# A change to a kernel

A Trainium2 kernel in raw Bass. Each change is traced through the code before it is run; then its result is given, and at the end why.

## The inputs

The reference program's inputs, by name, type and shape:

~~~text
L0_attn_a_x: float32 [2, 1024, 128]
L0_attn_a_ln1_w: float32 [128]
L0_attn_a_ln2_w: float32 [128]
L0_attn_a_w_in: float32 [256, 128]
L0_attn_a_w_gate: float32 [256, 128]
L0_attn_a_a_param: float32 [256]
L0_attn_a_w_a: float32 [256, 256]
L0_attn_a_w_out: float32 [128, 256]
L0_attn_a_w_mlp_gate: float32 [512, 128]
L0_attn_a_w_mlp_up: float32 [512, 128]
L0_attn_a_w_mlp_down: float32 [128, 512]
L0_attn_b_Wq: float32 [128, 128]
L0_attn_b_Wk: float32 [128, 128]
L0_attn_b_Wv: float32 [128, 128]
L0_attn_b_rel_bias_table: float32 [511, 16]
L0_attn_b_ln_gamma: float32 [128]
L0_attn_b_ln_beta: float32 [128]
L0_ffn_wi: float32 [512, 128]
L0_ffn_bi: float32 [512]
L0_ffn_wo: float32 [128, 512]
L0_ffn_bo: float32 [128]
L0_ffn_lora_A: float32 [8, 16, 128]
L0_ffn_lora_B: float32 [8, 512, 16]
L0_ffn_gate_w: float32 [8, 128]
L0_ffn_gate_b: float32 [8]
~~~

## The kernel

This version passes the check below. Parts that the changes do not touch are left out, as marked.

~~~python
import numpy as np
import concourse.bass as bass
from concourse import mybir
from contextlib import ExitStack
FP32 = mybir.dt.float32
BF16 = mybir.dt.bfloat16
ALU = mybir.AluOpType
ACT = mybir.ActivationFunctionType
AXX = mybir.AxisListType.X
P = 128
NB = 2
S = 1024
NT = S // P
HALF = S // 2
TH = NT // 2
BLOCKS = [(b, h) for b in range(NB) for h in range(2)]
REC = 2
FC = 4
NE, RANK = 8, 16
UW = P + NE
NH, HD = 16, 8
GH = 4
GW = GH * HD
NG = NH // GH
GROUPS = NB * NG
BUFS = 3
NPART = 3
STACK = NPART * NPART * HD
DEPTH = STACK + NPART
VW = 32
BIASW = 512
LAST = 510
# ... lines 33 to 39 stand in the diff
NORM_AT = {nb: i for i, nb in enumerate(NORMS)}
FLIPPED_AT = {nb: i for i, nb in enumerate(x for x in NORMS if x[0] != N_OUT)}
QK_BESIDE = 3
def logits_jobs(f, b):
    return [(f"T{f}.{b}.{h}", "act") for h in range(2)] + [(f"U{f}.{b}.{j}", "dve") for j in range(4)]
def ffn_order(f):
    jobs = []
    for q in range(len(BLOCKS) + 1):
        if q < 4:
            b, h = BLOCKS[q]
            jobs += [(f"X{f}.{b}.{h}.{k}", "act") for k in range(2)]
            if (f, q) == (1, 1):
                jobs += logits_jobs(f, 1)
            jobs += [(f"HA{f}.{b}.{h}.{c}", "act") for c in range(FC)]
        if f == 0 and q == QK_BESIDE:
            jobs += q_and_k(0)
        if q >= 1:
            jobs.append(("O%d.%d.%d" % (f, *BLOCKS[q - 1]), "act"))
        if q < 4:
            jobs += [(f"HB{f}.{b}.{h}.{c}", "dve") for c in range(FC)]
        if q >= 1:
            jobs.append(("R%d.%d.%d" % (f, *BLOCKS[q - 1]), "dve"))
        if (f, q) == (0, 0):
            jobs += logits_jobs(f, 1)
    return jobs
def q_and_k(b):
# ... lines 66 to 82 stand in the diff
        return [(f"Tmlp.{n}.{h}", "act") for h in range(2)]
    if stage == "logits":
        return logits_jobs(0, n)
    b, h = BLOCKS[n]
    if stage == "up":
        return [(f"{kind}.{b}.{h}.{c}", "dve") for c in range(FC) for kind in ("MG", "MU")]
    return [(f"MD.{b}.{h}", "act") if stage == "down" else (f"Rmlp.{b}.{h}", "dve")]
def dense_order():
    jobs = [job for stage, n in MIXER_PLAN for job in stage_jobs(stage, n)]
    return jobs + ffn_order(0) + values(0) + q_and_k(1) + values(1) + logits_jobs(1, 0) + ffn_order(1)
def assign_banks(order):
    bank, held, turn, turns = {}, set(), 0, list(range(8))
    for name, _ in order:
        if name == FIRST_BESIDE_RING:
            turn, turns = 0, [4, 5, 6, 7]
        if name in IN_LAST_GROUP:
            bank[name] = IN_LAST_GROUP[name]
            turn, turns = 0, [0, 1, 4, 5, 6, 7, 2, 3]
        elif name.startswith("HB"):
            bank[name] = bank["HA" + name[2:]]
            held.discard(bank[name])
        else:
            while turns[turn % len(turns)] in held:
                turn += 1
            bank[name] = turns[turn % len(turns)]
            turn += 1
            if name.startswith("HA"):
                held.add(bank[name])
    return bank
FIRST_BESIDE_RING = "O0.1.1"
IN_LAST_GROUP = {"T1.0.0": 0, "T1.0.1": 1, "U1.0.0": 2, "U1.0.1": 3, "U1.0.2": 0, "U1.0.3": 1, "X1.0.0.0": 2, "X1.0.0.1": 3,
                 **{f"{x}1.0.0.{c}": c if c < 2 else c + 2 for x in ("HA", "HB") for c in range(FC)},
                 "X1.0.1.0": 6, "X1.0.1.1": 7, "T1.1.0": 2, "T1.1.1": 3, "U1.1.0": 6, "U1.1.1": 7, "U1.1.2": 2, "U1.1.3": 3}
JOBS = dense_order()
BANK = assign_banks(JOBS)
INDEX = {name: i for i, (name, _) in enumerate(JOBS)}
LAST_IN_RING = [[n for n, _ in JOBS[:INDEX[FIRST_BESIDE_RING]] if BANK[n] == k][-1] for k in range(4)]
EMPTYING = {name: (c, sum(x[1] == c for x in JOBS[: i + 1])) for i, (name, c) in enumerate(JOBS)}
BEFORE = {name: ([None] + [n for n, _ in JOBS[:i] if BANK[n] == BANK[name]])[-1] for i, (name, _) in enumerate(JOBS)}
STEPS = 2 * NT
# ... lines 123 to 126 left out
AFTER_NEXT = [("max", 2, 0), ("turn", 1, 0)] + [("max", 2, k) for k in range(1, EARLY)]
# ... lines 128 to 131 left out
TURN_BEFORE, QK_BEFORE, V_BEFORE, CS_BEFORE = 12, (14, 16, 18, 20), (22, 24), 27
BIAS_AT = RING.index(("bias", 0, 0))
RING_BEFORE_LAST = [item for item in RING if item[1] < 2]
RING_LAST = [item for item in RING if item[1] < 1]
TURN_STEP, LOGITS_STEP, X_STEP = 4, 5, 10
def ring_of(left):
    return (RING_LAST, RING_BEFORE_LAST, RING)[min(left, 2)]
def ring_needs(items, k):
    kind, d, _ = items[k]
    made_from = {"turn": ("max", d, MAXES - 1), "bias_turn": ("bias", d, 0)}.get(kind)
    return max(k - 1, items.index(made_from) + 1) if made_from in items else k - 1
def build(nc, x_in, out, w, tab):
    ctx = ExitStack()
    with ctx:
        def sb(name, shape, dt=FP32):
            return ctx.enter_context(nc.sbuf_tensor(name, shape, dt))
        def sem(name):
            return ctx.enter_context(nc.semaphore(name))
        w_inT = sb("w_inT", [P, REC * P])
        w_gateT = sb("w_gateT", [P, REC * P])
        w_aT = sb("w_aT", [P, REC, REC * P])
        w_outT = sb("w_outT", [P, REC, P])
        mgT = sb("mgT", [P, FC * P])
        muT = sb("muT", [P, FC * P])
        mdT = sb("mdT", [P, FC, P])
        a_param = sb("a_param", [P, REC])
        ln1_w = sb("ln1_w", [P, 1])
        ln2_w = sb("ln2_w", [P, 1])
        wiT = sb("wiT", [P, FC * P])
        bi = sb("bi", [P, FC])
        woT = sb("woT", [P, FC, P])
        bo = sb("bo", [P, 1])
        bo2 = sb("bo2", [P, 1])
        agT = sb("agT", [P, UW])
        bT = sb("bT", [P, FC * P])
        gate_b = sb("gate_b", [P, NE])
        wqkvT = sb("wqkvT", [P, 3, P])
        gamma = sb("gamma", [P, P])
        beta = sb("beta", [P, P])
        t_last = sb("t_last", [P, GROUPS * GH])
# ... lines 172 to 178 stand in the diff
        x0 = sb("x0", [P, NB, NT, P])
        x = sb("x", [P, NB, NT, P])
        z = sb("z", [P, NB, NT, P])
        x1 = sb("x1", [P, NB, NT, P])
        nt = sb("nt", [P, NB, NT, P])
        v_all = x1[:].rearrange("p b t c -> p (b t c)").rearrange("p (g t c) -> p g t c", g=GROUPS, t=NT)
        o_tok = z[:].rearrange("p b t c -> p (b t c)").rearrange("p (g t c) -> p g t c", g=GROUPS, t=NT)
        stats = sb("stats", [P, NB, NT, 6])
        mv = sb("mv", [P, NB, NT, 2])
        veps = sb("veps", [P, NB, 2, 2 * TH])
        rstd = sb("rstd", [P, NB, 2, 2 * TH])
        msq = sb("msq", [P, NB, NT])
        hT = sb("hT", [P, NB, S])
        oT = sb("oT", [P, NB, S])
        DENSE = 11 * S
        TAIL = 8 * S
        arena = sb("arena", [P, NB * DENSE + TAIL])
        def carve(start, *shapes):
            tiles_ = []
            for shape in shapes:
                size = 1
                for n in shape:
                    size *= n
                flat = arena[:, start:start + size]
                axes = " ".join(f"a{i}" for i in range(len(shape)))
                tiles_.append(flat.rearrange(f"p ({axes}) -> p {axes}", **{f"a{i}": n for i, n in enumerate(shape)}) if len(shape) > 1 else flat)
                start += size
            return tiles_
        rec, mlp, moe = [], [], []
        for b in range(NB):
            rec.append(carve(b * DENSE, *[[REC, S]] * 5))
            mlp.append(carve(b * DENSE, [2, HALF], [2, HALF], [FC, S]))
            um, h0, h1, sum0, sum1, umT = carve(b * DENSE, [2, NT, P], [FC, HALF], [2, HALF], [FC, HALF], [FC, HALF], [2, S])
            if b == 0:
                def chunks(tile):
                    return tile[:].rearrange("p b t c -> p (b t c)").rearrange("p (c t) -> p c t", c=FC)
                h0, sum0 = chunks(x0), chunks(x1)
            moe.append([h0, h1, (sum0, sum1), um, umT])
        remains, part_words = [2, S], [2 * NPART * S // 2]
        q_words, rest_0, words_0 = carve(0, [BUFS * GH * S // 2], remains, part_words)
        rest_1, words_1, pvT, biasT, vpg = carve(DENSE, remains, part_words, [S], [BIASW], [BUFS, NT, GH, VW])
# ... lines 220 to 223 left out
        qs = q_words.bitcast(BF16).rearrange("p (n h t) -> p n h t", n=BUFS, h=GH)
        k_words, bias_raw = carve(NB * DENSE, [BUFS * GH * S // 2], [GH, BIASW])
        ks = k_words.bitcast(BF16).rearrange("p (n h t) -> p n h t", n=BUFS, h=GH)
        lg, ls, ls2, ex, key, pick0, pick1, pickd = (sb(n, [P, NB, NT, NE]) for n in
# ... lines 228 to 230 left out
        negmax = sb("negmax", [P, BUFS, GH * NT])
# ... lines 232 to 236 left out
        scratch = nc.dram_tensor("qk_scratch", (2, NPART, NB * P, S), BF16, kind="Internal").ap()
# ... lines 238 to 244 left out
        w_rec, w_mlp, w_ffn, w_att, bo2_ready, k_ones = (sem(n) for n in ("w_rec", "w_mlp", "w_ffn", "w_att", "bo2_ready", "k_ones"))
        zeroed, consts, v_ones = sem("zeroed"), sem("consts"), sem("v_ones")
        x_loaded = [sem(f"x_loaded{b}") for b in range(NB)]
        z_ready, stored = sem("z_ready"), sem("stored")
# ... lines 249 to 257 left out
        products_loaded = [[sem(f"products_loaded{n}{h}") for h in range(GH)] for n in range(BUFS)]
# ... lines 259 to 281 left out
        def _(sp):
# ... lines 283 to 288 left out
            for dst, src in ((agT[:], w["agT"]), (gate_b[:], w["gate_b"].broadcast_to([P, NE])), (wiT[:], w["wiT"]),
                             (bT[:], w["bT"]), (woT[:], rows_of(w["woT"]))):
                sp.dma_start(dst, src).then_inc(w_ffn, 16)
            for dst, src in ((wqkvT[:], rows_of(w["wqkvT"])), (gamma[:], w["gamma"].broadcast_to([P, P])),
                             (beta[:], w["beta"].broadcast_to([P, P])), (t_last[:], w["t_last"].broadcast_to([P, GROUPS * GH]))):
# ... lines 294 to 301 left out
            def load_products(G, buf):
                for h in range(GH):
                    head = bass.ds(G * GW + h * HD, HD)
                    for i in range(NPART):
                        rows = slice(i * NPART * HD, (i + 1) * NPART * HD)
                        sp.dma_start(qs[rows, buf, h, :], scratch[0, i, head, :].unsqueeze(0).broadcast_to([NPART, HD, S])).then_inc(products_loaded[buf][h], 16)
                        sp.dma_start(ks[rows, buf, h, :], scratch[1, :, head, :]).then_inc(products_loaded[buf][h], 16)
            def load_negmax(G, buf):
                sp.wait_ge(negmax_split, at(G, negmax_split, 1))
                for i in range(NPART):
                    sp.dma_start(qs[STACK + i:STACK + i + 1, buf, :, :].rearrange("o h (t q) -> o (h t) q", q=P),
                                 nm_part[:, i, :]).then_inc(negmax_loaded, 16)
            def load_bias(G):
                sp.dma_start(bias_raw, bass.AP(tensor=tab.tensor, offset=G * (GH * tab.shape[1]),
                                               ap=[[1, P], [tab.shape[1], GH], [1, BIASW]])).then_inc(bias_loaded, 16)
            def round_(G, n, left):
                if left >= 2:
                    sp.wait_ge(scores_filled, at(G, scores_filled, FIRST * GH))
                    load_products(G + 2, (n + 2) % BUFS)
                    sp.wait_ge(varying_ready, at(G, varying_ready, 2))
                    load_bias(G + 2)
                if left >= 1:
                    load_negmax(G + 1, (n + 1) % BUFS)
            load_bias(0)
            sp.wait_ge(k_ones, 1)
            store_parts(0)
            load_products(0, 0)
            load_products(1, 1)
            store_parts(1)
            sp.wait_ge(varying_ready, 1)
            load_bias(1)
            load_negmax(0, 0)
            with sp.Fori(0, (GROUPS - 2) // BUFS) as i:
                for n in range(BUFS):
                    round_(i * BUFS + n, n, 2)
            for G in range(GROUPS - 2, GROUPS):
                round_(G, G % BUFS, GROUPS - 1 - G)
            for b, h in BLOCKS:
                sp.wait_ge(*emptied(f"R1.{b}.{h}"))
                sp.dma_start(x_tiles(out, b)[:, h * TH:(h + 1) * TH, :], x[:, b, h * TH:(h + 1) * TH, :]).then_inc(stored, 16)
            sp.wait_ge(stored, len(BLOCKS) * 16)
        @block.gpsimd
        def _(pool):
            pool.dma_start(x0[:, 1], x_tiles(x_in, 1)).then_inc(x_loaded[1], 16)
            pool.memset(ident[:], 0.0).then_inc(zeroed, 1)
# ... lines 347 to 353 stand in the diff
            pool.affine_select(out=ident[:], in_=ident[:], compare_op=ALU.not_equal, fill=1.0, base=0,
                               pattern=[[-1, P]], channel_multiplier=1).then_inc(consts, 1)
            pool.wait_ge(consts, N_CONSTS)
            def rstds(n, b):
                for h in range(2):
                    pool.wait_ge(stats_ready, 2 * NORM_AT[n, b] + h + 1)
                    width = 2 * TH if n == N_REC else TH
                    pool.tensor_tensor(rstd[:, b, h, 0:width], veps[:, b, h, 0:width], neghalf[:, 0:width], ALU.pow).then_inc(rstd_ready, 1)
            for b in range(NB):
                rstds(N_REC, b)
            for b in range(NB):
                pool.wait_ge(rstd_ready, 2 * NORM_AT[N_REC, b] + 2)
                for t in range(NT):
# ... lines 367 to 372 stand in the diff
                pool.tensor_tensor(x[:, b], x0[:, b], x1[:, b], ALU.add).then_inc(x_summed, 1)
            for n in (N_FFN0, N_ATTN):
                for b in range(NB):
                    rstds(n, b)
            def v_copy(G, buf):
                pool.tensor_copy(vpg[:, buf, :, :, 0:HD], v_all[:, bass.ds(G, 1), :, :].rearrange("p o t (h d) -> p (o t) h d", d=HD)).then_inc(v_ready, 1)
            pool.wait_ge(w_att, 16 * 4)
            for h in range(2):
                pool.wait_ge(rstd_ready, 2 * NORM_AT[N_ATTN, 1] + h + 1)
                for t in range(h * TH, (h + 1) * TH):
                    last = pool.tensor_scalar(nt[:, 1, t, :], x[:, 1, t, :], mv[:, 1, t, 0:1], rstd[:, 1, h, t % TH:t % TH + 1],
                                              ALU.subtract, ALU.mult)
                last.then_inc(norm_ready, 1)
            for k in range(4):
                which, h = k // 2, k % 2
                pool.wait_ge(qk_mid, 4 + k + 1)
                pool.tensor_tensor(qk_part[1][:, which, 2, h * HALF:(h + 1) * HALF], qk_rest[1][:, which, h * HALF:(h + 1) * HALF],
                                   qk_part[1][:, which, 1, h * HALF:(h + 1) * HALF], ALU.subtract).then_inc(qk_low, 1)
            for b in range(NB):
                pool.wait_ge(norm_ready, 2 * FLIPPED_AT[N_ATTN, b] + 2)
                pool.tensor_tensor(x[:, b], x[:, b], beta[:].unsqueeze(1).broadcast_to([P, NT, P]), ALU.add).then_inc(x_beta, 1)
            pool.wait_ge(*emptied("R0.1.1"))
            pool.memset(vpg, 0.0).then_inc(zeroed, 1)
            pool.wait_ge(zeroed, 2)
            pool.memset(vpg[:, :, :, :, HD:HD + 1], 1.0).then_inc(v_ones, 1)
            pool.wait_ge(v_ones, 1)
            def vary(G):
                pool.tensor_tensor(varying, bias_raw[:, :, ::-1], t_last[:, bass.ds(G * GH, GH)].unsqueeze(2).broadcast_to([P, GH, BIASW]),
                                   ALU.subtract).then_inc(varying_ready, 1)
            pool.wait_ge(*emptied("V.1.1"))
            v_copy(0, 0)
            v_copy(1, 1)
            for b in range(NB):
                pool.wait_ge(qk_stored[b], 64)
            pool.wait_ge(bias_loaded, 16)
            vary(0)
            def round_(G, n, left):
                pool.wait_ge(ring_filled, at(G, ring_filled, BIAS_AT + 1))
                pool.wait_ge(bias_loaded, at(G, bias_loaded, 32))
                pool.tensor_tensor(pause[:], neghalf[:], neghalf[:], ALU.add)
                vary(G + 1)
                if left >= 2:
                    v_copy(G + 2, (n + 2) % BUFS)
                pool.drain()
            with pool.Fori(0, (GROUPS - 2) // BUFS) as i:
                for n in range(BUFS):
                    round_(i * BUFS + n, n, 2)
            round_(GROUPS - 2, (GROUPS - 2) % BUFS, 1)
# ... lines 421 to 424 left out
        def _(act):
            for dst, src in ((ln1_w[:], w["ln1_w"]), (a_param[:], w["a_param"]), (ln2_w[:], w["ln2_w"]), (bi[:], w["bi"]), (bo[:], w["bo"])):
                act.dma_start(dst, src).then_inc(w_small, 16)
            def take(name, dst, func=ACT.Identity, signal=None, **kw):
                act.wait_ge(filled, INDEX[name] + 1)
                act.activation(dst, banks[:, BANK[name], :], func, **kw).then_inc(signal or act_emptied, 1)
            def half(tile, h):
                return tile[:, h * HALF:(h + 1) * HALF]
            def ffn(f):
                for q in range(len(BLOCKS) + 1):
# ... lines 435 to 438 left out
                        for c in range(FC):
                            expand_chunk(f, q, c)
                    if f == 0 and q == QK_BESIDE:
                        q_and_k(0)
                    if q >= 1:
                        b, h = BLOCKS[q - 1]
                        take(f"O{f}.{b}.{h}", half(oT[:, b], h), bias=bo2[:])
                    if (f, q) == (0, 0):
                        turn_norm(f, 1)
                    if (f, q) in ((0, 0), (1, 1)):
                        route(f, 1)
            def turn_norm(f, b):
                for h in range(2):
                    take(f"T{f}.{b}.{h}", half(hT[:, b], h))
            def route(f, b):
                act.wait_ge(logits_ready, NB * f + b + 1)
                act.activation(ex[:, b], ls[:, b], ACT.Exp).then_inc(exps_ready, 1)
                act.wait_ge(second_ready, NB * f + b + 1)
                act.activation(e2[:, b], m2[:, b], ACT.Exp).then_inc(exp2_ready, 1)
            def expand_x(f, q):
                b, h = BLOCKS[q]
                for k in range(2):
                    take(f"X{f}.{b}.{h}.{k}", half(moe[b][4][:, k, :], h))
            def expand_chunk(f, q, c):
                b, h = BLOCKS[q]
                if h:
                    act.wait_ge(h_ready, (f * len(BLOCKS) + q - 1) * FC + c + 1)
                take(f"HA{f}.{b}.{h}.{c}", moe[b][0][:, c, :], ACT.Relu, bias=bi[:, c:c + 1])
            def part_of(b, k, i):
                return half(qk_part[b][:, k // 2, i, :], k % 2)
            def mid(b, k):
                act.wait_ge(*emptied(f"QK.{b}.{k // 2}.{k % 2}"))
                act.activation(part_of(b, k, 1), half(qk_rest[b][:, k // 2, :], k % 2), ACT.Copy).then_inc(qk_mid, 1)
            def q_and_k(b):
                for h in range(2):
                    take(f"Tatt.{b}.{h}", half(hT[:, b], h))
                for k in range(4):
                    take(f"QK.{b}.{k // 2}.{k % 2}", part_of(b, k, 0), ACT.Copy, signal=qk_high)
                    if k:
                        mid(b, k - 1)
# ... lines 479 to 491 stand in the diff
                for h in range(2):
                    for c in range(REC):
                        take(f"G.{b}.{h}.{c}", half(gT[:, c, :], h), ACT.Sigmoid)
                for c in range(REC):
                    act.wait_ge(one_minus_sq, REC * b + c + 1)
                    act.activation(sT[:, c, :], sT[:, c, :], ACT.Sqrt, bias=tiny[:]).then_inc(root_ready, 1)
            def gates(q):
                b, h = BLOCKS[q]
                sg = mlp[b][0]
                for c in range(FC):
                    k = h * FC + c
                    if k >= 2:
# ... lines 504 to 510 stand in the diff
                        take(f"WO.{n}.{h}", half(oT[:, n], h))
                elif stage == "turn":
                    for h in range(2):
                        take(f"Tmlp.{n}.{h}", half(hT[:, n], h), scale=ln2_w[:])
                elif stage == "up":
                    gates(n)
                elif stage == "down":
                    b, h = BLOCKS[n]
# ... lines 519 to 525 stand in the diff
            q_and_k(1)
            def take_pv(G, q):
                act.wait_ge(pv_done, at(G, pv_done, NT * (q + 1)))
                act.activation(half(pvT, q), pv_bank, ACT.Copy).then_inc(pv_out, 1)
            def step(G, g, s):
                if s >= 2 or not (isinstance(G, int) and G == 0):
                    act.wait_ge(pv_done, at(G, pv_done, s - 1))
                for h in range(GH):
                    n = s * GH + h
                    act.wait_ge(scores_filled, at(G, scores_filled, n + 1))
                    act.activation(probs[s % 2][:, h, :], score_bank(g, n), ACT.Exp, scale=SCALE).then_inc(exp_done, 1)
                    if h == GH - 2 and s == 0 and not (isinstance(G, int) and G == 0):
                        take_pv(G - 1, 1)
                    if h == GH - 2 and s == NT:
                        act.wait_ge(ring_filled, at(G, ring_filled, 0))
                        take_pv(G, 0)
            def round_(G, n):
                for s in range(FIRST, STEPS):
                    step(G, n, s)
                for s in range(FIRST):
                    step(G + 1, n + 1, s)
            for s in range(FIRST):
                step(0, 0, s)
            with act.Fori(0, (GROUPS - 2) // BUFS) as i:
                for n in range(BUFS):
                    round_(i * BUFS + n, n)
            round_(GROUPS - 2, GROUPS - 2)
            for s in range(FIRST, STEPS):
                step(GROUPS - 1, GROUPS - 1, s)
                if s == TURN_STEP:
                    turn_norm(1, 0)
                if s == X_STEP:
                    route(1, 0)
                    expand_x(1, 0)
            take_pv(GROUPS - 1, 1)
            for c in range(FC):
                expand_chunk(1, 0, c)
            ffn(1)
        @block.vector
        def _(dve):
            def bank(name, width=HALF):
# ... lines 567 to 575 left out
            def stats_half(n, b, src, h):
# ... lines 577 to 588 left out
                elif n == N_REC:
# ... lines 590 to 610 left out
            def per_tile(v):
                return v.unsqueeze(2).broadcast_to([P, NT, NE])
            ranks = rank_of[:].unsqueeze(1).broadcast_to([P, NT, NE])
# ... lines 614 to 622 left out
            def route(f, b):
                for j in range(NT // 2):
                    wait_filled(f"U{f}.{b}.{j}")
                    u = bank(f"U{f}.{b}.{j}", 2 * UW).rearrange("p (t c) -> p t c", c=UW)
                    dve.tensor_tensor(lg[:, b, 2 * j:2 * j + 2, :], u[:, :, P:UW], gate_b[:].unsqueeze(1).broadcast_to([P, 2, NE]), ALU.add)
# ... lines 628 to 644 left out
                for j in range(NT // 2):
                    u = bank(f"U{f}.{b}.{j}", 2 * UW).rearrange("p (t c) -> p t c", c=UW)[:, :, 0:P].rearrange("p t (e r) -> p t e r", r=RANK)
                    for k, pick in enumerate((pick0, pickd)):
                        last = dve.tensor_tensor(um[:, k, 2 * j:2 * j + 2, :].rearrange("p t (e r) -> p t e r", r=RANK), u,
                                                 pick[:, b, 2 * j:2 * j + 2, :].unsqueeze(3).broadcast_to([P, 2, NE, RANK]), ALU.mult)
# ... lines 650 to 657 left out
            def sums(f, q):
                b, h = BLOCKS[q]
                h0, h1, hs, _, _ = moe[b]
# ... lines 661 to 692 left out
            def one_minus(b):
                aT, sT = rec[b][2:4]
                for c in range(REC):
                    dve.wait_ge(*emptied(f"A.{b}.1.{c}"))
                    dve.tensor_tensor(sT[:, c, :], aT[:, c, :], aT[:, c, :], ALU.mult)
                    dve.drain()
                    dve.tensor_scalar(sT[:, c, :], sT[:, c, :], -1.0, 1.0, ALU.mult, ALU.add).then_inc(one_minus_sq, 1)
            def scan(b, c):
                xinT, gT, aT, sT, yT = rec[b]
                dve.wait_ge(root_ready, REC * b + c + 1)
                dve.tensor_tensor(sT[:, c, :], sT[:, c, :], xinT[:, c, :], ALU.mult)
                dve.drain()
                dve.tensor_tensor_scan(yT[:, c, :], aT[:, c, :], sT[:, c, :], 0.0, ALU.mult, ALU.add)
                dve.drain()
                dve.wait_ge(*emptied(f"G.{b}.1.{c}"))
                dve.tensor_tensor(yT[:, c, :], yT[:, c, :], gT[:, c, :], ALU.mult).then_inc(y_ready, 1)
            def add_rec(b):
                dve.wait_ge(z_ready, b + 1)
                for h in range(2):
                    wait_filled(f"Rrec.{b}.{h}")
                    dve.tensor_tensor(x1[:, b, tiles(h), :], z[:, b, tiles(h), :], bank(f"Rrec.{b}.{h}").rearrange("p (t d) -> p t d", d=P), ALU.add).then_inc(dve_emptied, 1)
                    dve.drain()
                    stats_half(N_MLP, b, x1, h)
                dve.nop().then_inc(x1_ready, 1)
                for h in range(2):
                    normed_half(N_MLP, b, x1, h)
            def products(q):
                b, h = BLOCKS[q]
                sg, sgu, m_T = mlp[b]
                for c in range(FC):
                    k = h * FC + c
                    dve.wait_ge(gate_sig, q * FC + c + 1)
                    dve.tensor_tensor(sgu[:, k % 2, :], sg[:, k % 2, :], bank(f"MG.{b}.{h}.{c}"), ALU.mult).then_inc(dve_emptied, 1)
                    wait_filled(f"MU.{b}.{h}.{c}")
                    dve.wait_ge(*emptied(f"MG.{b}.{h}.{c}"))
                    dve.tensor_tensor(m_T[:, c, h * HALF:(h + 1) * HALF], sgu[:, k % 2, :], bank(f"MU.{b}.{h}.{c}"), ALU.mult).then_inc(dve_emptied, 1)
            def add_mlp(q):
                b, h = BLOCKS[q]
                dve.wait_ge(x_summed, b + 1)
                wait_filled(f"Rmlp.{b}.{h}")
                dve.tensor_tensor(x[:, b, tiles(h), :], x[:, b, tiles(h), :], bank(f"Rmlp.{b}.{h}").rearrange("p (t d) -> p t d", d=P), ALU.add).then_inc(dve_emptied, 1)
# ... lines 734 to 741 stand in the diff
            products(1)
            add_rec(1)
            dve.wait_ge(w_ffn, 16 * 5)
            add_mlp(0)
            products(2)
            add_mlp(1)
            norm(N_FFN0, 0, x)
            products(3)
            route(0, 0)
            add_mlp(2)
            add_mlp(3)
            norm(N_FFN0, 1, x)
            def part_of(b, k, i):
                return qk_part[b][:, k // 2, i, (k % 2) * HALF:(k % 2 + 1) * HALF]
            def rest_of(b, k):
                return qk_rest[b][:, k // 2, (k % 2) * HALF:(k % 2 + 1) * HALF]
            def low(b, k):
                dve.wait_ge(qk_mid, 4 * b + k + 1)
                dve.tensor_tensor(part_of(b, k, 2), rest_of(b, k), part_of(b, k, 1), ALU.subtract).then_inc(qk_low, 1)
            def rest(b, k):
                dve.wait_ge(qk_high, 4 * b + k + 1)
                dve.tensor_tensor(rest_of(b, k), bank(f"QK.{b}.{k // 2}.{k % 2}"), part_of(b, k, 0), ALU.subtract).then_inc(dve_emptied, 1)
            def take_values(b, h):
                wait_filled(f"V.{b}.{h}")
                dve.tensor_copy(v_all[:, b * NG:(b + 1) * NG, tiles(h), :], bank(f"V.{b}.{h}").rearrange("p (t g c) -> p g t c", g=NG, c=GW)).then_inc(dve_emptied, 1)
            def take_sum(b):
                wait_filled(f"CS.{b}")
                dve.tensor_tensor(cs[:, b].rearrange("p (h d) -> p h d", d=HD), bank(f"CS.{b}", P).rearrange("p (h d) -> p h d", d=HD),
                                  t_last[:, b * NH:(b + 1) * NH].unsqueeze(2).broadcast_to([P, NH, HD]), ALU.mult).then_inc(dve_emptied, 1)
            def row_0():
                norm(N_ATTN, 0, x)
                for k in range(4):
                    rest(0, k)
                    if k:
                        low(0, k - 1)
                low(0, 3)
            ffn(0, {QK_BESIDE: row_0})
            dve.wait_ge(w_att, 16 * 4)
            def max_item(slot, buf, k):
                return dve.tensor_reduce(negmax[:, buf, k:k + 1], slot.rearrange("p a b -> p (a b)"), axis=AXX, op=ALU.max, negate=True)
# ... lines 782 to 790 left out
            def constant_part(G):
                part = cs[:].rearrange("p b (g c) -> p (b g) c", g=NG)[:, bass.ds(G, 1), :]
                return part.rearrange("p o (h d) -> p o h d", d=HD).broadcast_to([P, TH, GH, HD])
            def empty(G, g, item, slot):
                kind, d, k = item
                if kind == "max":
                    max_item(slot, (g + d) % BUFS, k).then_inc(ring_emptied, 1)
                elif kind == "turn":
                    split_negmax(slot)
                elif kind == "bias":
                    dve.tensor_copy(biasT, slot[:, 0, :]).then_inc(ring_emptied, 1)
                elif kind == "bias_turn":
                    dve.tensor_tensor(bias_tok[:], slot[:, 0, :].rearrange("p (t g v) -> p t g v", g=GH, v=VW)[:, :, :, 0:HD],
                                      constant_part(G), ALU.add).then_inc(ring_emptied, 1)
                else:
# ... lines 806 to 809 left out
                    dve.tensor_tensor(dst, o[:, :, :, 0:HD], rl[:].unsqueeze(3).broadcast_to([P, NT, GH, HD]), ALU.mult).then_inc(ring_emptied, 1)
# ... lines 811 to 863 left out
            with dve.Fori(0, (GROUPS - 2) // BUFS) as i:
                for n in range(BUFS):
                    round_items(i * BUFS + n, n, RING)
# ... lines 867 to 878 left out
        def _(pe):
# ... lines 880 to 892 left out
            def half(tile, h):
                return tile[:, h * HALF:(h + 1) * HALF]
# ... lines 895 to 903 left out
            def logits(f, b):
                for j in range(NT // 2):
# ... lines 906 to 908 left out
                    for i in range(2):
                        last = pe.matmul(banks[:, BANK[name], i * UW:(i + 1) * UW], chunk(hT[:, b], 2 * j + i), agT[:], start=True, stop=True)
                    last.then_inc(filled, 1)
            def key_or_query(b, k):
                which, h = k // 2, k % 2
                pe.wait_ge(*emptied(f"Tatt.{b}.{h}"))
                dense(f"QK.{b}.{which}.{h}", [(wqkvT[:, which, :], half(hT[:, b], h))])
            def value_half(b, h):
                name = f"V.{b}.{h}"
                begin(name)
                for i in range(TH):
                    last = pe.matmul(banks[:, BANK[name], i * P:(i + 1) * P], chunk(hT[:, b], h * TH + i), wqkvT[:, 2, :], start=True, stop=True)
# ... lines 921 to 927 left out
            def base(f, q, c):
# ... lines 929 to 931 left out
                pe.matmul(banks[:, BANK[name], :], chunk(wiT, c), half(hT[:, b], h), start=True, stop=False, skip_group_check=True)
            def lora(f, q, c, k):
# ... lines 934 to 937 left out
                pe.matmul(banks[:, BANK[name], :], chunk(bT, c), half(moe[b][4][:, k, :], h), start=False, stop=k == 1, skip_group_check=True).then_inc(filled, 1)
            def turn_products(f, q):
                b, h = BLOCKS[q]
                if h == 0:
                    pe.wait_ge(*emptied(f"U{f}.{b}.3"))
                for k in range(2):
                    flip(f"X{f}.{b}.{h}.{k}", [moe[b][3][:, k, h * TH + i, :] for i in range(TH)])
            def ffn(f):
                for q in range(len(BLOCKS) + 1):
                    if q < 4 and (f, q) != (1, 0):
                        turn_products(f, q)
                        if (f, q) == (1, 1):
                            pe.wait_ge(ring_emptied, at(GROUPS - 1, ring_emptied, len(RING_LAST)))
                            flip_norm(N_FFN1, 1, f"T{f}")
                            logits(f, 1)
                        base(f, q, 0)
                        base(f, q, 1)
                        pe.wait_ge(*emptied("X%d.%d.%d.1" % (f, *BLOCKS[q])))
                        for c in range(FC):
                            if c >= 2:
                                base(f, q, c)
                            lora(f, q, c, 0)
                    if f == 0 and q == QK_BESIDE:
                        pe.wait_ge(w_att, 16 * 4)
                        flip_norm(N_ATTN, 0, "Tatt")
                        for k in range(4):
                            key_or_query(0, k)
                    if q >= 1:
                        b, h = BLOCKS[q - 1]
                        name = f"O{f}.{b}.{h}"
                        begin(name)
                        for c in range(FC):
                            pe.wait_ge(h_ready, (f * len(BLOCKS) + q - 1) * FC + c + 1)
                            last = pe.matmul(banks[:, BANK[name], :], woT[:, c, :], moe[b][2][h][:, c, :], start=c == 0, stop=c == FC - 1)
                        last.then_inc(filled, 1)
                    if q < 4 and (f, q) != (1, 0):
                        for c in range(FC):
                            lora(f, q, c, 1)
                    if 1 <= q < 4 or (f == 1 and q == 4):
                        back(f"O{f}", f"R{f}", *BLOCKS[q - 1])
                    if (f, q) == (0, 0):
# ... lines 979 to 992 stand in the diff
                        dense(f"A.{b}.{h}.{c}", [(chunk(w_aT[:, k, :], c), half(xinT[:, k, :], h)) for k in range(REC)])
                for h in range(2):
# ... lines 995 to 1001 stand in the diff
                    for h in range(2):
                        dense(f"WO.{n}.{h}", [(w_outT[:, k, :], half(rec[n][4][:, k, :], h)) for k in range(REC)])
                    for h in range(2):
                        back("WO", "Rrec", n, h)
                elif stage == "turn":
                    flip_norm(N_MLP, n, "Tmlp")
                elif stage == "up":
                    b, h = BLOCKS[n]
                    pe.wait_ge(w_mlp, 16 * 3)
                    pe.wait_ge(*emptied(f"Tmlp.{b}.{h}"))
                    for c in range(FC):
                        dense(f"MG.{b}.{h}.{c}", [(chunk(mgT, c), half(hT[:, b], h))])
                        dense(f"MU.{b}.{h}.{c}", [(chunk(muT, c), half(hT[:, b], h))])
                elif stage == "down":
                    b, h = BLOCKS[n]
                    pe.wait_ge(*emptied(f"MU.{b}.{h}.{FC - 1}"))
                    dense(f"MD.{b}.{h}", [(mdT[:, c, :], half(mlp[b][2][:, c, :], h)) for c in range(FC)])
                elif stage == "add":
                    back("MD", "Rmlp", *BLOCKS[n])
                else:
                    pe.wait_ge(w_ffn, 16 * 5)
                    flip_norm(N_FFN0, n, "T0")
                    logits(0, n)
            ffn(0)
            def max_item(G, g, slot, d, k):
                buf = (g + d) % BUFS
                h, t = k // NT, k % NT
                if t == 0:
                    pe.wait_ge(products_loaded[buf][h], (G + d - buf) * (16 * 2 * NPART // BUFS) + 16 * 2 * NPART)
                for half_ in range(2):
                    last = pe.matmul(slot[:, half_, :], qs[0:STACK, buf, h, t * P:(t + 1) * P], ks[0:STACK, buf, h, half_ * HALF:(half_ + 1) * HALF],
                                     start=True, stop=True)
                return last
            def turn_maxes(g, slot, d):
                return pe.transpose(slot[0:GH * NT, 0, 0:P], negmax[:, (g + d) % BUFS, :], ident[:])
            def bias_part(G, g, slot):
                pe.wait_ge(varying_ready, at(G, varying_ready, 1))
                for t in range(NT - 1, TH - 1, -1):
                    skip = (NT - 1 - t) * P
                    for h in range(GH):
                        last = pe.matmul(slot[32 * h:32 * h + VW, 0, 0:BIASW - skip], vpg[:, g % BUFS, t, h, :], varying[:, h, skip:BIASW],
# ... lines 1043 to 1053 left out
            def fill(G, g, item, slot):
                kind, d, k = item
                if kind == "max":
                    last = max_item(G, g, slot, d, k)
                elif kind == "turn":
                    last = turn_maxes(g, slot, d)
                elif kind == "bias":
                    last = bias_part(G, g, slot)
                elif kind == "bias_turn":
# ... lines 1063 to 1073 left out
            def scores(G, g, s, h):
# ... lines 1075 to 1080 left out
                pe.matmul(score_bank(g, n), ks[0:DEPTH, g % BUFS, h, t * P:(t + 1) * P], qs[0:DEPTH, g % BUFS, h, q * HALF:(q + 1) * HALF],
                          start=True, stop=True).then_inc(scores_filled, 1)
            def weigh(G, g, s):
# ... lines 1084 to 1090 left out
                for h in range(GH):
                    last = pe.matmul(pv_bank[32 * h:32 * h + VW, :], vpg[:, g % BUFS, t, h, :], probs[s % 2][:, h, :],
                                     start=t == 0, stop=t == NT - 1)
                last.then_inc(pv_done, 1)
            def step(G, g, s, fill_item, ring):
# ... lines 1096 to 1102 left out
                elif not (isinstance(G, int) and G == 0):
# ... lines 1104 to 1148 left out
            with pe.Fori(0, (GROUPS - 2) // BUFS) as i:
                for n in range(BUFS):
                    round_(i * BUFS + n, n, RING)
# ... lines 1152 to 1176 left out
def kernel(**inputs):
# ... lines 1178 to 1183 left out
    laid = {
        "x": a["attn_a_x"], "ln1_w": col(a["attn_a_ln1_w"]), "ln2_w": col(a["attn_a_ln2_w"]),
        "w_inT": a["attn_a_w_in"].T, "w_gateT": a["attn_a_w_gate"].T, "w_aT": a["attn_a_w_a"].T, "w_outT": a["attn_a_w_out"].T,
        "a_param": col(a["attn_a_a_param"], REC), "mgT": a["attn_a_w_mlp_gate"].T, "muT": a["attn_a_w_mlp_up"].T,
# ... lines 1188 to 1194 left out
        "bT": a["ffn_lora_B"].transpose(0, 2, 1).reshape(P, FC * P), "gate_b": a["ffn_gate_b"].reshape(1, NE),
# ... lines 1196 to 1198 left out
    for name, v in laid.items():
        arrays[f"in_{name}"] = np.ascontiguousarray(v)
        aps[name] = nc.dram_tensor(f"in_{name}", v.shape, FP32, kind="ExternalInput").ap()
    out = nc.dram_tensor("out", (NB, S, P), FP32, kind="ExternalOutput").ap()
    build(nc, aps.pop("x"), out, aps, aps.pop("tab"))
    return run_bass_kernel_spmd(nc, [arrays], core_ids=[0]).results[0]["out"]
~~~

## The check

Each version is built for the chip and then run in the instruction-level simulator with its race detector on. The run must end, and the outputs must be finite and agree with the reference within bounds. A version can fail by a data race, a semaphore race, a deadlock, NaN or inf, wrong values, a read of memory that it has not written, or a refusal by the build. The simulator fills memory that was never written with NaN and refuses most reads of bytes that still belong to an earlier tile.

## Change 1, to the kernel above

~~~diff
--- before.py
+++ after.py
@@ -33,7 +33,7 @@
 LN_EPS, RMS_EPS = 1e-5, 1e-6
 SCALE = float(P) ** -0.5
 UNDERFLOW = -87.336544
-N_CONSTS = 5 + NE
+N_CONSTS = 4 + NE
 ONE_PAIR = float(np.array([0x3F803F80], np.uint32).view(np.float32)[0])
 N_REC, N_MLP, N_FFN0, N_ATTN, N_OUT, N_FFN1 = range(6)
 NORMS = [(n, b) for n in range(4) for b in range(NB)] + [(n, b) for b in range(NB) for n in (N_OUT, N_FFN1)]
@@ -66,17 +66,14 @@
     return [(f"Tatt.{b}.{h}", "act") for h in range(2)] + [(f"QK.{b}.{w}.{h}", "dve") for w in range(2) for h in range(2)]
 def values(b):
     return [(f"V.{b}.{h}", "dve") for h in range(2)] + [(f"CS.{b}", "dve")]
-MIXER_PLAN = (("rec", 0), ("rec", 1), ("rec_out", 0), ("turn", 0), ("up", 0), ("up", 1), ("rec_out", 1), ("down", 0),
+MIXER_PLAN = (("rec_in", 0), ("rec", 0), ("rec_in", 1), ("rec_out", 0), ("rec", 1), ("turn", 0), ("up", 0), ("up", 1), ("rec_out", 1), ("down", 0),
               ("down", 1), ("add", 0), ("turn", 1), ("up", 2), ("add", 1), ("down", 2), ("up", 3), ("logits", 0),
               ("add", 2), ("down", 3), ("add", 3))
 def stage_jobs(stage, n):
+    if stage == "rec_in":
+        return [(f"Trec.{n}.{h}", "act") for h in range(2)] + [(f"XI.{n}.{h}.{c}", "act") for h in range(2) for c in range(REC)]
     if stage == "rec":
-        jobs = [(f"Trec.{n}.{h}", "act") for h in range(2)]
-        for kind in ("XI", "A", "G"):
-            for x, y in ((0, 0), (0, 1), (1, 0), (1, 1)):
-                h, c = (y, x) if kind == "A" else (x, y)
-                jobs.append((f"{kind}.{n}.{h}.{c}", "act"))
-        return jobs
+        return [(f"A.{n}.{h}.{c}", "act") for c in range(REC) for h in range(2)] + [(f"G.{n}.{h}.{c}", "act") for h in range(2) for c in range(REC)]
     if stage == "rec_out":
         return [(f"WO.{n}.{h}", "act") for h in range(2)] + [(f"Rrec.{n}.{h}", "dve") for h in range(2)]
     if stage == "turn":
@@ -172,7 +169,6 @@
         ident = sb("ident", [P, P])
         ones = sb("ones", [P, P])
         rank_of = sb("rank_of", [P, NE])
-        one_pair = sb("one_pair", [P, 1])
         neghalf = sb("neghalf", [P, 2 * TH])
         tiny = sb("tiny", [P, 1])
         zero_t = sb("zero_t", [P, NT])
@@ -347,7 +343,6 @@
             pool.memset(neghalf[:], -0.5).then_inc(consts, 1)
             pool.memset(ones[:], 1.0).then_inc(consts, 1)
             pool.memset(tiny[:], 1e-8).then_inc(consts, 1)
-            pool.memset(one_pair[:], ONE_PAIR).then_inc(consts, 1)
             for e in range(NE):
                 pool.memset(rank_of[:, e:e + 1], float(NE - e)).then_inc(consts, 1)
             pool.wait_ge(zeroed, 1)
@@ -367,6 +362,7 @@
                     last = pool.tensor_scalar(z[:, b, t, :], x0[:, b, t, :], mv[:, b, t, 0:1], rstd[:, b, t // TH, t % TH:t % TH + 1],
                                               ALU.subtract, ALU.mult)
                 last.then_inc(z_ready, 1)
+            pool.memset(k_words, ONE_PAIR).then_inc(k_ones, 1)
             for b in range(NB):
                 rstds(N_MLP, b)
                 pool.wait_ge(x1_ready, b + 1)
@@ -479,13 +475,14 @@
                 mid(b, 3)
             act.wait_ge(consts, N_CONSTS)
             act.wait_ge(w_small, 16 * 5)
+            def recurrent_in(b):
+                for h in range(2):
+                    take(f"Trec.{b}.{h}", half(hT[:, b], h), scale=ln1_w[:])
+                for h in range(2):
+                    for c in range(REC):
+                        take(f"XI.{b}.{h}.{c}", half(rec[b][0][:, c, :], h))
             def recurrent(b):
-                xinT, gT, aT, sT, _ = rec[b]
-                for h in range(2):
-                    take(f"Trec.{b}.{h}", half(hT[:, b], h), scale=ln1_w[:])
-                for h in range(2):
-                    for c in range(REC):
-                        take(f"XI.{b}.{h}.{c}", half(xinT[:, c, :], h))
+                _, gT, aT, sT, _ = rec[b]
                 for c in range(REC):
                     for h in range(2):
                         take(f"A.{b}.{h}.{c}", half(aT[:, c, :], h), ACT.Sigmoid, bias=a_param[:, c:c + 1])
@@ -504,7 +501,9 @@
                         act.wait_ge(*emptied(f"MG.{b}.{(k - 2) // FC}.{(k - 2) % FC}"))
                     take(f"MG.{b}.{h}.{c}", sg[:, k % 2, :], ACT.Sigmoid, signal=gate_sig)
             for stage, n in MIXER_PLAN:
-                if stage == "rec":
+                if stage == "rec_in":
+                    recurrent_in(n)
+                elif stage == "rec":
                     recurrent(n)
                 elif stage == "rec_out":
                     for h in range(2):
@@ -519,7 +518,6 @@
                     take(f"MD.{b}.{h}", half(oT[:, b], h))
                 elif stage == "logits":
                     turn_norm(0, n)
-            act.activation(k_words[64:96], one_pair[64:96].broadcast_to([32, BUFS * GH * S // 2]), ACT.Copy).then_inc(k_ones, 1)
             act.wait_ge(bo2_ready, 1)
             route(0, 0)
             ffn(0)
@@ -734,8 +732,8 @@
             one_minus(0)
             for c in range(REC):
                 scan(0, c)
+            add_rec(0)
             one_minus(1)
-            add_rec(0)
             scan(1, 0)
             products(0)
             scan(1, 1)
@@ -979,14 +977,15 @@
                         flip_norm(N_FFN0, 1, f"T{f}")
                         logits(f, 1)
             pe.wait_ge(consts, N_CONSTS)
-            def recurrent(b):
-                xinT = rec[b][0]
+            def recurrent_in(b):
                 flip_norm(N_REC, b, "Trec")
                 pe.wait_ge(w_rec, 16 * 4)
                 for h in range(2):
                     pe.wait_ge(*emptied(f"Trec.{b}.{h}"))
                     for c in range(REC):
                         dense(f"XI.{b}.{h}.{c}", [(chunk(w_inT, c), half(hT[:, b], h))])
+            def recurrent(b):
+                xinT = rec[b][0]
                 for c in range(REC):
                     for h in range(2):
                         pe.wait_ge(*emptied(f"XI.{b}.{h}.1"))
@@ -995,7 +994,9 @@
                     for c in range(REC):
                         dense(f"G.{b}.{h}.{c}", [(chunk(w_gateT, c), half(hT[:, b], h))])
             for stage, n in MIXER_PLAN:
-                if stage == "rec":
+                if stage == "rec_in":
+                    recurrent_in(n)
+                elif stage == "rec":
                     recurrent(n)
                 elif stage == "rec_out":
                     pe.wait_ge(y_ready, REC * (n + 1))
~~~

### Trace

1. Hunks in order.
 - `N_CONSTS` goes from 13 to 12.
 - `MIXER_PLAN` and `stage_jobs` split `rec` into `rec_in` (Trec, XI) and `rec` (A, G). The order becomes in0, rec0, in1, out0, rec1, turn0.
 - The `one_pair` tensor and its Pool memset go.
 - Pool gains `memset(k_words, ONE_PAIR)` with `k_ones`, after the `z_ready` loop.
 - ACT: `recurrent` is split, dispatch gains `rec_in`, and the old `k_words[64:96]` activation goes.
 - DVE: `add_rec(0)` now precedes `one_minus(1)`.
 - PE: the same split and the same dispatch.

2. Constants count. Increments of `consts` are neghalf, ones, tiny (3), eight `rank_of` columns, and the `affine_select`: 3 + 8 + 1 = 12. The old code added `one_pair` for 13. `N_CONSTS = 4 + NE` is 12, so each waiter still waits for all of them and none waits for a thirteenth. The only printed reader of `one_pair` was the removed activation.

3. Job order against each engine's program. The single `filled` counter and the two emptied counters need JOBS to equal the real order.
 - PE: `recurrent_in` flips Trec.h, then XI for h, c. `recurrent` does A for c, h, then G for h, c.
 - ACT: it takes Trec, XI (h, c), A (c, h), G (h, c).
 - `stage_jobs` lists A `for c ... for h` and G `for h ... for c`. All three agree, and both engines walk the same `MIXER_PLAN`.
 - DVE jobs in JOBS: Rrec.0, up 0, up 1, Rrec.1, Rmlp 0. DVE runs add_rec(0), products(0), products(1), add_rec(1), add_mlp(0). The A and G jobs belong to ACT, so moving `one_minus(1)` alters no DVE count.

4. Banks. The turn runs 0 to 7 without held banks here.
 - Trec.0: 0,1. XI.0: 2-5. A.0: 6,7,0,1. G.0: 2-5.
 - Trec.1: 6,7. XI.1: 0-3. WO.0: 4,5. Rrec.0: 6,7.
 - A.1: 0-3. G.1: 4-7. Tmlp.0: 0,1.
 - That is 32 jobs before turn0, as before (14+14+4), so later banks do not move.
 - `BEFORE` is recomputed from the new order. The body of `begin`, which should use it, is left out and unchanged.

5. Does the new order make a cycle?
 - ACT in rec0 takes A.0 and G.0, then waits `one_minus_sq` 1 and 2. DVE gives them after A.0.1.0 and A.0.1.1 are emptied, which PE and ACT did already.
 - ACT raises `root_ready` 1, 2, and DVE scans to `y_ready` 2 after the G.0.1.c counts. PE fills Trec.1 and XI.1 meanwhile, with ACT emptying them.
 - PE then meets `y_ready` 2 and fills WO.0. ACT takes WO.0 before rec1, so PE can fill Rrec.0.
 - DVE at `add_rec(0)` waits `z_ready` 1, which Pool gives from N_REC statistics alone, and Rrec.0.
 - ACT does not need `one_minus(1)` before WO.0, so this link is open.

6. Middle part: G.1.1.0 and G.1.1.1 use banks 6 and 7, last held by Rrec.0.0 and Rrec.0.1.
 - Could PE wait for DVE while DVE waits for PE? DVE empties both within `add_rec(0)`; between them stands `stats_half`, and the printed waits need nothing of rec1.
 - `normed_half(N_MLP, 0)` needs Pool's `rstds(N_MLP, 0)`, which waits for `stats_ready` 5 and 6 (NORM_AT is 2). DVE makes these in the same `add_rec(0)`, before `nop().then_inc(x1_ready)`.
 - Pool reaches that after the z loops and the memset, which waits for nothing of DVE's.
 - The bodies of `stats_half` and `normed_half` are partly left out.
 - DVE then runs `one_minus(1)` after A.1, giving 3 and 4. ACT completes both roots before Tmlp.0 and gates(0), so `scan(1, 0)` and `scan(1, 1)` get `root_ready` 3 and 4.
 - PE's later `y_ready` 4 needs products(0) and scan(1,1), both fed by fills before rec_out 1. No cycle closes.

7. Buffer reuse with the new overlap.
 - `rec[0]`: xinT 0-2S, gT 2S-4S, aT 4S-6S, sT 6S-8S, yT 8S-10S. `mlp[0]`: sg and sgu 0-2S, m_T 2S-6S.
 - ACT's first write of sg comes after it took WO.0, whose fill followed `y_ready` 2. Thus DVE has finished its reads of xinT[0] and gT[0], and PE its reads in A.0.
 - Batch 1 lies at DENSE = 11S onward, so Trec.1, XI.1 and A.1 touch other words and `hT[:, 1]`.
 - Tmlp.0 overwrites `hT[:, 0]` after its own fill count; matmuls start and complete in program order on PE, and G.0 stands earlier.
 - nt[:, 0] is rewritten in `add_rec(0)` only after Rrec.0, which follows Trec.0 on PE.

8. DVE neighbours. By the Trainium skill's Vector engine page the pipeline drain alone does not make a same-engine read after write safe.
 - scan(0,1) ends with yT; add_rec(0) reads z and the bank.
 - add_rec(0) ends on nt; one_minus(1) touches aT[1] and sT[1].
 - Next, scan(1,0) reads sT, but behind `root_ready` 3, hence behind ACT's wait on `one_minus_sq`. Inside one_minus a `dve.drain()` stands between the dependent pair. No fresh adjacent dependence appears.

9. The memset of `k_words`.
 - It begins at 2·11S with 3·4·1024/2 = 6144 words, and bias_raw takes 2048 more, exactly TAIL = 8S. No dense tile of either batch reaches that place, so the early write hits nobody.
 - It now covers all 128 partitions instead of 64:96. Rows 72-74, used by `ks[0:DEPTH]`, hold the 0x3F803F80 pair, two bf16 ones.
 - Rows 0-71 are overwritten by `load_products`. Could a load land before the memset? `sp.wait_ge(k_ones, 1)` stands before `load_products(0, 0)`, and a Pool instruction's completion means its writes have landed.
 - PE reads of rows 72-74 follow `products_loaded`, whose DMAs were issued after that wait. The order reaches PE.
 - Operand legality: SBUF fp32 on Pool, a plain memset, start word-aligned. `k_words` is an access pattern like `vpg`, which is also memset bare.

10. Waits lost with the removed activation: none was attached to it. Did `k_ones` from ACT also protect the qs loads over 0-6S? It used to fire before `route(0, 0)`, earlier than ffn(0) on ACT, so it never ordered the reads of batch 0's MoE tiles. Whatever protects them lies in the unchanged `store_parts` waits, which are left out.

11. Weighing. The riskiest new access is Pool's whole-partition write of `k_words` against the product loads, closed by `sp.wait_ge(k_ones, 1)`. The next risk is a cycle through G.1.1.0 on bank 6, open because ACT takes WO.0 before rec1 and DVE runs add_rec(0) first. Counts, banks and orders agree, and no fault was found; the remaining doubt sits in left-out bodies. The forecast is that the version will pass.

Verdict before the run: it passes the check (chance of passing: 90 in 100).

### Result

The version passed the check.

## Why change 1 passed

A near version failed with a data race:

~~~text
RaceCondition: Serialization hazard (Pool instruction with Q7 core 4 writing SBUF partitions 64-79 then Pool instruction with Q7 core 0 writing SBUF partitions 64-79): the earlier instruction is Pool instruction #39 and engine Pool is only synchronized with Pool instructions through #23 when the current instruction issues; two Q7 cores both reading, or both writing, the same 16 SBUF partitions at the same time can corrupt data and hang the Pool engine (seen on trn2 hardware). Make the Pool engine wait for the earlier instruction's completion before it issues the current one.
Earlier instruction:
[cut]
~~~

From that version to this one:

~~~diff
--- before.py
+++ after.py
@@ -363,5 +363,5 @@
                                               ALU.subtract, ALU.mult)
                 last.then_inc(z_ready, 1)
-            pool.memset(k_words[64:96], ONE_PAIR).then_inc(k_ones, 1)
+            pool.memset(k_words, ONE_PAIR).then_inc(k_ones, 1)
             for b in range(NB):
                 rstds(N_MLP, b)
~~~

The likeliest place to break is the added Pool line `pool.memset(k_words, ONE_PAIR).then_inc(k_ones, 1)`. It follows the `z` writes of `pool.tensor_scalar(z[:, b, t, :], ...)` with no wait between.

The near version wrote `k_words[64:96]` there. Q7 cores are counted from the operand's start partition, so core 0 served 64-79. The `z` writes start at partition 0, so core 4 serves 64-79 in them. The message names this pair of cores: #39 is the earlier instruction, and Pool is synchronized only through #23. The 16 instructions #24 to #39 match the 2·8 `z` writes, which follow the last N_REC `rstds` write; the wait before the second batch's `z` writes covers Pool only through that write, so #39 is likely the last `z` write. Different bytes do not help: the message's rule concerns two cores writing the same 16 partitions, and the GPSIMD page says consecutive Pool instructions are no barrier between cores.

Writing all of `k_words` starts at partition 0. Core 4 then serves 64-79 in both instructions and takes them in turn. The next printed Pool compute, `rstds(N_MLP, b)`, also starts at 0. In the kernel before the change, ACT wrote these rows, so no Pool pair existed.

The wider write is harmless: rows 0-71 are loaded after `sp.wait_ge(k_ones, 1)`, rows 72-74 hold the ones, and the printed matmuls read only up to `DEPTH`, 75.

On a chip. No chip run of this version is shown, and a pass in the simulator leaves that open.

The trace in hindsight. The forecast was right, but its reasons miss the nearest risk. Step 9 decided it: it saw the write cover "all 128 partitions instead of 64:96", yet tested only bytes, loads and legality, not which Q7 core serves which partitions beside the `z` writes. Step 11 then ranks that write against the product loads; the near run shows the Pool neighbour was the closer danger. 12 constants, 32 jobs, banks 6 and 7, `stats_ready` 5 and 6, and 6144 + 2048 = 8S all recount. Step 7's remark on `nt` rests on left-out norm and flip code, step 6 partly on left-out `stats_half`, and step 10 on left-out `store_parts`. The pass settles their doubts for the simulator only.

To carry over. When a write moves to the Pool queue on a slice of partitions, work out which Q7 core serves each 16 partitions, counting from the operand's start, and compare with every earlier Pool instruction not yet waited for, even where the bytes differ.
